# A change to a kernel

A Trainium2 kernel in raw Bass. Each change is traced through the code before it is run; then its result is given, and at the end why.

## The inputs

From the reference program:

~~~python
kernel_name = 'mk_vit_tower_cls_d2_tok_img256_r4_fed615'
~~~

The reference program's inputs, by name, type and shape:

~~~text
x: float32 [8, 64, 128, 64]
cls_tok: float32 [1, 1, 64]
L0_tok_W: float32 [64, 1152]
L0_attn_W_Q: float32 [64, 64]
L0_attn_W_K: float32 [64, 64]
L0_attn_W_V: float32 [64, 64]
L0_ffn_gate_w: float32 [64, 16]
L0_ffn_gate_b: float32 [16]
L0_ffn_w1: float32 [16, 64, 128]
L0_ffn_b1: float32 [16, 128]
L0_ffn_w2: float32 [16, 128, 64]
L0_ffn_b2: float32 [16, 64]
L0_ffn_gamma: float32 [64]
L0_ffn_beta: float32 [64]
L1_attn_W_qkv: float32 [192, 64]
L1_attn_b_qkv: float32 [192]
L1_attn_kln_w: float32 [16, 1, 4]
L1_attn_kln_b: float32 [16, 1, 4]
L1_attn_vln_w: float32 [16, 1, 4]
L1_attn_vln_b: float32 [16, 1, 4]
L1_attn_W_proj: float32 [64, 64]
L1_attn_b_proj: float32 [64]
L1_ffn_Wq_pk: float32 [64, 512]
L1_ffn_pk_keys: float32 [2, 64, 8, 32]
L1_ffn_Wq: float32 [64, 512]
L1_ffn_keys_table: float32 [32768, 64]
L1_ffn_values_table: float32 [32768, 64]
L1_ffn_Wo: float32 [512, 64]
~~~

## The kernel

This version passes the check below. Parts that the changes do not touch are left out, as marked.

~~~python
from contextlib import ExitStack
import numpy as np
import concourse.bass as bass
import concourse.mybir as mybir
from concourse.alu_op_type import AluOpType as ALU
F32 = mybir.dt.float32
F16 = mybir.dt.float16
BF16 = mybir.dt.bfloat16
ACT = mybir.ActivationFunctionType
AX_X = mybir.AxisListType.X
B, C_IN, T_IN, V_IN = 8, 64, 128, 64
D = 64
# ... lines 13 to 15 left out
P = 114
NI = 9
PAD = NI * P
G = NI * B
# ... lines 20 to 23 left out
H = 8
NK = 64
TOPK = 16
C3 = 3 * P
NC = G // 3
# ... lines 29 to 62 left out
class Chain:
    def __init__(self, eng, sem):
        self.eng, self.sem, self.n = eng, sem, 0
# ... lines 66 to 74 left out
    def restart(self):
        self.join()
        self.eng.sem_clear(self.sem)
        self.n = 0
def wait_alone(eng, sem, value, passed):
    eng.wait_ge(sem, value)
    eng.sem_inc(passed, 1)
# ... lines 82 to 86 left out
    def sem(name):
        return ctx.enter_context(nc.semaphore(phase + "_" + name))
    return sb, ps, sem
def embed(nc, t, d):
    with ExitStack() as ctx:
        sb, ps, sem = pool_of(ctx, nc, "embed")
# ... lines 93 to 101 left out
        s_x = [sem("x_in0"), sem("x_in1")]
        s_o = [sem("out_stored0"), sem("out_stored1")]
        s_ps, s_sb, s_passed = sem("tok_ps"), sem("tok_sb"), sem("waits_passed")
# ... lines 105 to 108 left out
        def _(sp):
# ... lines 110 to 122 left out
            with sp.Fori(0, B // 2) as i:
                ready = [sp.snap(i * 4 + 1), sp.snap(i * 4 + 3)]
                for k in range(2):
                    wait_alone(sp, s_ps, ready[k], s_passed)
                    sp.dma_start(xt[:, k, :, :, :], xv[i, k]).then_inc(s_x[k], 16)
        @block.tensor
        def _(pe):
# ... lines 130 to 136 left out
            pe.sem_inc(s_ps, 3)
            with pe.Fori(0, B // 2) as i:
                for k in range(2):
                    pe.wait_ge(s_x[k], (i + 1) * 16)
                    for half in range(2):
                        pe.wait_ge(s_sb, i * 4 + (2 * k + half + 1))
                        for vt in range(4):
                            n0 = 2 * (4 * half + vt)
                            for q in range(PATCH // 2):
                                xq = xt[:, k, q % 4, n0 + q // 4:n0 + q // 4 + 2, :].rearrange("p m v -> p (m v)")
                                mm = nc.tensor.matmul(psE[:, half, vt * D:(vt + 1) * D], xq, gw[:, q, :],
# ... lines 148 to 150 left out
        def _(dve):
# ... lines 152 to 154 left out
            dve.sem_inc(s_sb, 2)
            with dve.Fori(0, B // 2) as i:
# ... lines 157 to 163 left out
        def _(act):
            for k in range(2):
                act.sem_inc(s_o[k], 32)
            with act.Fori(0, B // 2) as i:
                for k in range(2):
                    act.wait_ge(s_sb, i * 4 + (2 * k + 4))
                    for n2 in range(2):
                        act.dma_start(h0[i, k, 1:SEQ, :].rearrange("(v vt two) o -> two v vt o", vt=8, two=2)[n2],
# ... lines 172 to 178 left out
def layer0_and_kv(nc, t, d, kvs):
    with ExitStack() as ctx:
        sb, ps, sem = pool_of(ctx, nc, "layer0")
# ... lines 182 to 220 left out
        s_c, s_load, s_store, s_passed = sem("consts_in"), sem("tile_in"), sem("tile_stored"), sem("waits_passed")
# ... lines 222 to 233 left out
        def _(sp):
# ... lines 235 to 239 left out
            for dst, src in loads:
                sp.dma_start(dst[:, :], src).then_inc(s_c, 16)
            sp.dma_start(w1[:, :, :], t["w1"]).then_inc(s_c, 16)
            sp.dma_start(w2[:, :, :], t["w2"]).then_inc(s_c, 16)
            with sp.Fori(0, NI) as i:
# ... lines 245 to 249 left out
                wait_alone(sp, s_kv, nxt, s_passed)
                wait_alone(sp, s_q3, nxt, s_passed)
# ... lines 252 to 255 left out
                wait_alone(sp, s_store, stored, s_passed)
        @block.tensor
        def _(pe):
            def to_T(src, into, n=B):
                for b in range(n):
                    mm = pe.transpose(into[0:src.shape[2], b // 4, (b % 4) * P:(b % 4 + 1) * P], src[:, b, :], ident[0:P, 0:P])
                return mm
            pe.wait_ge(s_c, 16 * 19)
            with pe.Fori(0, NI) as i:
                nxt = i + 1
                wait_alone(pe, s_xn, nxt, s_passed)
# ... lines 267 to 272 left out
                wait_alone(pe, s_qk, nxt, s_passed)
# ... lines 274 to 289 left out
                wait_alone(pe, s_x2, nxt, s_passed)
# ... lines 291 to 295 left out
                wait_alone(pe, s_gates, nxt, s_passed)
# ... lines 297 to 320 left out
                wait_alone(pe, s_x3, nxt, s_passed)
# ... lines 322 to 333 left out
        def _(act):
            act.wait_ge(s_c, 16 * 19)
            with act.Fori(0, NI) as i:
# ... lines 337 to 339 left out
                def copy_T(src, dst, s, rows=D):
                    for u in range(2):
                        ins = act.copy(dst[0:rows, u, :], src[0:rows, u, 0:HALF])
# ... lines 343 to 380 left out
        def _(dve):
# ... lines 382 to 386 left out
            c.restart()
            dve.wait_ge(s_c, 16 * 19)
            with dve.Fori(0, NI) as i:
# ... lines 390 to 412 left out
                for u in range(2):
                    src = psQ[0:P, u, :].rearrange("p (a e) -> p a e", e=32)
                    c.send(v.tensor_tensor(ra[:, 8 * u:8 * u + 8, :, :].rearrange("p a w e -> p (a w) e"), src,
                                           rope[:, 0, :].unsqueeze(1).to_broadcast([P, 16, 32]), ALU.mult))
                    c.send(v.tensor_tensor(rb[:, 8 * u:8 * u + 8, :, :].rearrange("p a w e -> p (a w) e"), src,
# ... lines 418 to 490 left out
                wait_alone(dve, s_kv, nxt, s_passed)
                c.restart()
def linear_attention(nc, t, d, kvs):
    with ExitStack() as ctx:
        sb, ps, sem = pool_of(ctx, nc, "linear")
# ... lines 496 to 503 left out
        s_c, s_load, s_store, s_passed = sem("consts_in"), sem("tile_in"), sem("tile_stored"), sem("waits_passed")
# ... lines 505 to 509 left out
        def _(sp):
            for dst, src in ((ident, t["ident"]), (headmask, t["headmask"]), (wp, t["wp3"]),
                             (bp, t["bp3"].to_broadcast([P, D]))):
                sp.dma_start(dst[:, :], src).then_inc(s_c, 16)
            with sp.Fori(0, NI) as i:
# ... lines 515 to 518 left out
                wait_alone(sp, s_xT, i + 1, s_passed)
                sp.dma_start(d["h2"][i], hb[:, :, :]).then_inc(s_store, 16)
                sp.dma_start(d["x4T"][:, 0:G * P].rearrange("o (i u n) -> i o u n", i=NI, u=2)[i], xT[:, :, :]).then_inc(s_store, 16)
                wait_alone(sp, s_store, i * 32 + 32, s_passed)
            sp.dma_start(d["x4T"][:, G * P:G * P + C3], xT[:, 0, 0:C3]).then_inc(s_store, 16)
            sp.wait_ge(s_store, NI * 32 + 16)
        @block.tensor
        def _(pe):
            pe.wait_ge(s_c, 64)
            pe.wait_ge(s_kvm, 1)
            with pe.Fori(0, NI) as i:
                nxt = i + 1
                wait_alone(pe, s_load, i * 64 + 64, s_passed)
# ... lines 532 to 540 left out
                wait_alone(pe, s_xn, nxt, s_passed)
# ... lines 542 to 545 left out
        def _(act):
            with act.Fori(0, NI) as i:
# ... lines 548 to 557 left out
        def _(dve):
# ... lines 559 to 561 left out
            dve.wait_ge(s_c, 64)
            v.tensor_tensor(kvs[:, :, :], kvs[:, :, :], headmask[:, :].unsqueeze(1).to_broadcast([D, B, D]),
                            ALU.mult).then_inc(s_kvm, 1)
            with dve.Fori(0, NI) as i:
# ... lines 566 to 586 left out
                v.tensor_tensor(xn[:, :, :], xn[:, :, :], std.unsqueeze(2).to_broadcast(full), ALU.mult).then_inc(s_xn, 1)
                c.restart()
KT = 32
LA = 4
UNITS_BEFORE = 16
UNITS = 32
FREE_AT = (2, 17, 22, 27)
def units_at(h, kt):
    if h >= 1 and kt == 7:
        return [("kv", h - 1)]
    if h >= 1 and kt == 12:
        return [("keysT", h - 1)]
    if kt not in FREE_AT:
        return []
    k = FREE_AT.index(kt)
    if h == 1:
        return [("query", k)]
    g = h // 6
    n = 4 * (h - (2, 6)[g]) + k
    if h in (2, 3, 6, 7) and n < 6:
        return [("score", n // 2, 2 * (n % 2) + g)]
    return []
FIRST_UNITS = [("query", k) for k in range(4)] + [("score", t, 2 * p + g) for g in range(2) for t in range(3) for p in range(2)]
LAST_UNITS = [("kv", H - 1), ("keysT", H - 1)]
STACK_AT = {4: 0, 9: 1, 14: 2}
ACT_BEHIND, DVE_BEHIND = 4, 3
PIECES = {1: "max0", 2: "max1", 4: "drop0", 5: "drop1", 7: "next0", 8: "next1", 10: "shift",
          12: "sums", 14: "smax", 15: "sdrop", 16: "snext", 18: "bound", 20: "parts", 27: "low", 29: "scale"}
def memory(nc, t, d, tab, s_tab):
    with ExitStack() as ctx:
        sb, ps, sem = pool_of(ctx, nc, "memory")
        ident, ident16 = sb("ident", [128, 128]), sb("ident16", [128, 128], F16)
        wqpk, pkeys = sb("wqpk", [D, 4, 128]), sb("pkeys", [128, 4, 4, NK])
        sel = sb("sel", [128, 2, 8, 128], F16)
        xT = sb("xT", [D, C3])
        qpk = sb("qpk", [128, 4, C3])
        sc = sb("sc", [P, 3, 2, H, NK])
        t16, tr = sb("t16", [P, 3, 2, TOPK]), sb("tr", [P, 3, 2, TOPK])
        tmp = sb("tmp", [P, 3, 2, NK])
        cand, ctmp = sb("cand", [P, 3, NCAND]), sb("ctmp", [P, 3, NCAND])
        c16, e16 = sb("c16", [P, 3, TOPK]), sb("e16", [P, 3, TOPK])
        thr = sb("thr", [P, 3, 3])
        rz = sb("rz", [P, 3])
        ab, lo32 = sb("ab", [P, 2, 3, NK]), sb("lo32", [P, 2, 3, NK])
        stk = sb("stk", [P, 2, 3, 5, 2, 32], F16)
        stack = sb("stack", [128, 2, 4, C3], F16)
        scale = sb("scale", [P, 4, 3])
        ew, ww = sb("ew", [128, 4, C3]), sb("ww", [128, 4, C3])
        kvT = sb("kvT", [128, C3])
        kvo = sb("kvo", [P, 2, 3, 2 * D])
        kT = sb("kT", [D, 2, C3])
        psS = ps("psS", [128, 4, 512])
        psKV = ps("psKV", [128, 2, 512])
        psT = ps("psT", [128, 4, 2, P], F16)
        psM = ps("psM", [128, 512])
        s_c, s_x, s_passed, s_id = sem("consts_in"), sem("chunk_in"), sem("waits_passed"), sem("ident16")
        s_sum, s_exp, s_weight = sem("sums"), sem("exps"), sem("weights")
        s_acc, s_kvT = sem("head_product"), sem("head_product_sb")
        s_unit, s_unit_used = sem("unit"), sem("unit_used")
        s_T, s_T_used = sem("stack_ps"), sem("stack_sb")
        s_sel_chain = sem("selection_chain")
        s_bound, s_ex, s_parts, s_hi, s_lo, s_stk = sem("bound"), sem("ex"), sem("parts"), sem("hi"), sem("lo"), sem("stk")
        s_kvo, s_kT = sem("kv_scaled"), sem("keysT_sb")
        s_stored = [sem("stored0"), sem("stored1")]
        block = ctx.enter_context(nc.Block())
        @block.sync
        def _(sp):
            sp.dma_start(ident[:, :], t["ident"]).then_inc(s_c, 16)
            sp.dma_start(wqpk[:, :, :], t["wqpk"].rearrange("d (k n) -> d k n", k=4)).then_inc(s_c, 16)
            sp.dma_start(sel[:, :, :, :], t["sel"].rearrange("r (o s m) -> r o s m", o=2, s=8)).then_inc(s_c, 16)
            sp.wait_ge(s_id, 1)
            for blk in range(4):
                for k in range(4):
                    sp.dma_start(pkeys[32 * k:32 * k + 32, blk, k, :],
                                 t["pkeys"][(4 * blk + k) * 32:(4 * blk + k + 1) * 32, :]).then_inc(s_c, 16)
            sp.dma_start(xT[:, :], d["x4T"][:, 0:C3]).then_inc(s_x, 16)
            for k in range(2):
                sp.sem_inc(s_stored[k], 32)
            sp.wait_ge(s_unit, 4)
            with sp.Fori(0, NC) as c:
# ... lines 667 to 674 stand in the diff
        @block.tensor
        def _(pe):
            def sums(c, n):
                h, kt = (n // KT) % H, n % KT
                v, q = kt // 8, kt % 8
                pe.matmul(psS[:, n % 4, 0:C3], sel[:, v % 2, q, :], stack[:, h % 2, v, :],
                          start=True, stop=True).then_inc(s_sum, 1)
            def unit(c, j, u):
                kind = u[0]
                pe.wait_ge(s_unit_used, c * UNITS + (UNITS_BEFORE + j) if not (type(c) is int) else UNITS_BEFORE + j)
                if kind == "query":
                    if type(c) is int:
                        pe.wait_ge(s_x, 16)
                    else:
                        pe.wait_ge(s_x, c * 16 + 32)
                    mm = pe.matmul(psM[:, 0:C3], wqpk[:, u[1], :], xT[:, :], start=True, stop=True)
                elif kind == "score":
                    _, ti, blk = u
                    mm = pe.matmul(psM[0:P, 0:4 * NK], qpk[:, blk, ti * P:(ti + 1) * P],
                                   pkeys[:, blk, :, :].rearrange("r k n -> r (k n)"), start=True, stop=True)
                elif kind == "kv":
                    wait_alone(pe, s_kvT, c * H + (u[1] + 1 + 2), s_passed)
                    for ti in range(3):
                        mm = pe.transpose(psM[0:P, ti * 128:(ti + 1) * 128], kvT[:, ti * P:(ti + 1) * P], ident[:, :])
                else:
                    wait_alone(pe, s_kvo, c * H + (u[1] + 1), s_passed)
                    for ti in range(3):
                        mm = pe.transpose(psM[0:D, ti * P:(ti + 1) * P], kvo[:, u[1] % 2, ti, 0:D], ident[0:P, 0:P])
                mm.then_inc(s_unit, 1)
            def turn(c, h, ti):
                one = type(c) is int
                if ti == 0:
                    if one:
                        pe.wait_ge(s_stk, h + 1)
                    else:
                        wait_alone(pe, s_stk, c * H + (h + 1), s_passed)
                if one:
                    if ti:
                        pe.wait_ge(s_T_used, 3 * h + ti)
                else:
                    wait_alone(pe, s_T_used, c * (3 * H) + (3 * h + ti), s_passed)
                for v in range(4):
                    mm = pe.transpose(psT[:, v, 0, :], stk[:, h % 2, ti, v:v + 2, :, :].rearrange("p v w e -> p (v w e)"),
                                      ident16[0:P, 0:P])
                mm.then_inc(s_T, 1)
            pe.wait_ge(s_c, 16 * 19)
            for j, u in enumerate(FIRST_UNITS):
                unit(0, j - UNITS_BEFORE, u)
            pe.wait_ge(s_id, 2)
            for ti in range(3):
                turn(0, 0, ti)
            pe.wait_ge(s_T_used, 3)
            for n in range(LA):
                sums(0, n)
            pe.wait_ge(s_tab, 16 * H)
            with pe.Fori(0, NC) as c:
                j = 0
                for h in range(H):
                    for kt in range(KT):
                        n = h * KT + kt
                        if kt == 0:
                            pe.wait_ge(s_kvT, c * H + (h + 1))
                        pe.wait_ge(s_weight, c * (H * KT) + (n + 1))
                        mm = pe.matmul(psKV[:, h % 2, 0:C3], tab[h][:, kt, :], ww[:, n % 4, :],
                                       start=(kt == 0), stop=(kt == KT - 1))
                        if kt == KT - 1:
                            mm.then_inc(s_acc, 1)
                        if kt == KT - LA:
                            pe.wait_ge(s_T_used, c * (3 * H) + 3 * (h + 2))
                        sums(c, n + LA)
                        for u in units_at(h, kt):
                            unit(c, j, u)
                            j += 1
                        if kt in STACK_AT:
                            turn(c, h + 1, STACK_AT[kt])
                for u in LAST_UNITS:
                    unit(c, j, u)
                    j += 1
                assert j == UNITS
        @block.scalar
        def _(act):
            def unit(c, j, u):
                kind = u[0]
                one = type(c) is int
                if kind == "kv":
                    return
                act.wait_ge(s_unit, UNITS_BEFORE + j + 1 if one else c * UNITS + (UNITS_BEFORE + j + 1))
                if kind == "query":
                    act.copy(qpk[:, u[1], :], psM[:, 0:C3]).then_inc(s_unit_used, 1)
                elif kind == "score":
# ... lines 765 to 770 left out
                else:
                    h = u[1]
                    act.wait_ge(s_stored[h % 2], c * (16 * H) + 32 * (h // 2 + 1))
                    act.copy(kT[:, h % 2, :], psM[0:D, 0:C3]).then_inc(s_kT, 1)
                    act.wait_ge(s_kT, c * H + (h + 1))
                    act.sem_inc(s_unit_used, 1)
# ... lines 777 to 790 left out
            def low(c, s):
# ... lines 792 to 794 left out
                src = ab[:, 0, :, 0:32]
                act.copy(stk[:, s % 2, :, 4, 0, :], src)
                act.mul(stk[:, s % 2, :, 4, 1, :], lo32[:, 0, :, 0:32], 2048.0).then_inc(s_stk, 1)
            act.sem_inc(s_kvT, 2)
# ... lines 799 to 806 left out
            with act.Fori(0, NC) as c:
                j = 0
                for h in range(H):
                    for kt in range(KT):
                        n = h * KT + kt
                        act.wait_ge(s_sum, c * (H * KT) + (n + 1))
                        act.activation(ew[:, n % 4, :], psS[:, n % 4, 0:C3], ACT.Exp).then_inc(s_exp, 1)
                        if h and kt == ACT_BEHIND + 1:
                            act.wait_ge(s_acc, c * H + h)
                            act.copy(kvT[:, :], psKV[:, (h - 1) % 2, 0:C3]).then_inc(s_kvT, 1)
                        for u in units_at(h, kt - ACT_BEHIND):
                            unit(c, j, u)
                            j += 1
                        if kt - ACT_BEHIND in STACK_AT:
                            from_turn(c, h + 1, STACK_AT[kt - ACT_BEHIND])
                        if kt == 23:
                            roots(c, h + 2)
                        if kt == 25:
                            high(c, h + 2)
                        if kt == 30:
                            low(c, h + 2)
                act.wait_ge(s_acc, c * H + H)
                act.copy(kvT[:, :], psKV[:, 1, 0:C3]).then_inc(s_kvT, 1)
# ... lines 830 to 833 left out
        def _(dve):
# ... lines 835 to 838 left out
            def piece(c, s, what):
                h = s % H
                one = type(c) is int
                rows = [(ti, w) for ti in range(3) for w in range(2)]
                ch.join()
                if what == "max0" and not one:
                    if s >= H:
                        wait_alone(dve, s_unit_used, c * UNITS + (UNITS_BEFORE + SCORES_A), s_passed)
                    elif s == 4:
                        wait_alone(dve, s_unit_used, c * UNITS + (UNITS_BEFORE + SCORES_B - UNITS), s_passed)
                if what in ("max0", "max1"):
                    for ti, w in rows[3 * int(what[-1]):][:3]:
                        ch.send(v.max(t16[:, ti, w, 0:8], sc[:, ti, w, h, :]))
                elif what in ("drop0", "drop1"):
                    for ti, w in rows[3 * int(what[-1]):][:3]:
                        ch.send(v.match_replace(tmp[:, ti, w, :], t16[:, ti, w, 0:8], sc[:, ti, w, h, :], -3.0e38))
                elif what in ("next0", "next1"):
                    for ti, w in rows[3 * int(what[-1]):][:3]:
                        ch.send(v.max(t16[:, ti, w, 8:16], tmp[:, ti, w, :]))
                elif what == "shift":
                    if not one:
                        wait_alone(dve, s_stk, c * H + s, s_passed)
                    elif s:
# ... lines 862 to 866 left out
                elif what == "sums":
# ... lines 868 to 870 left out
                        ch.send(v.tensor_tensor(dst, tr[:, :, 0, a:a + na].unsqueeze(3).to_broadcast([P, 3, na, nb]),
                                                tr[:, :, 1, 0:nb].unsqueeze(2).to_broadcast([P, 3, na, nb]), ALU.add))
                        o += na * nb
                elif what == "smax":
                    for ti in range(3):
                        ch.send(v.max(c16[:, ti, 0:8], cand[:, ti, :]))
                elif what == "sdrop":
                    for ti in range(3):
                        ch.send(v.match_replace(ctmp[:, ti, :], c16[:, ti, 0:8], cand[:, ti, :], -3.0e38))
                elif what == "snext":
                    for ti in range(3):
                        ch.send(v.max(c16[:, ti, 8:16], ctmp[:, ti, :]))
                elif what == "bound":
                    ch(v.tensor_scalar(thr[:, 0, :], c16[:, :, TOPK - 1], 1.0 + 2.0 ** -20, -(2.0 ** -16), ALU.mult, ALU.add))
                    ch(v.tensor_scalar(thr[:, 0, :], thr[:, 0, :], -87.0, None, ALU.max))
                    v.tensor_scalar(thr[:, 1, :], thr[:, 0, :], SHIFT, None, ALU.add).then_inc(s_bound, 1)
                    if one:
                        dve.wait_ge(s_bound, at(c, s))
                    else:
                        wait_alone(dve, s_bound, at(c, s), s_passed)
                elif what == "parts":
                    ch(v.tensor_tensor(ab[:, 0, :, :], ab[:, 0, :, :], thr[:, 1, :].unsqueeze(2).to_broadcast([P, 3, NK]), ALU.subtract))
                    if not one:
                        wait_alone(dve, s_T, c * (3 * H) + 3 * (s - 1), s_passed)
                    v.tensor_scalar(ab[:, :, :, :], ab[:, :, :, :], -30000.0, None, ALU.max).then_inc(s_parts, 1)
                elif what == "low":
                    if one:
                        dve.wait_ge(s_hi, at(c, s))
                    else:
                        wait_alone(dve, s_hi, at(c, s), s_passed)
                    for w in range(2):
                        ins = v.tensor_tensor(lo32[:, w, :, :].rearrange("p t (u e) -> p t u e", u=2),
                                              ab[:, w, :, :].rearrange("p t (u e) -> p t u e", u=2),
                                              stk[:, s % 2, :, w:w + 3:2, 0, :], ALU.subtract)
                    ins.then_inc(s_lo, 1)
                elif what == "scale":
                    if one:
                        dve.wait_ge(s_ex, at(c, s))
                    else:
                        wait_alone(dve, s_ex, at(c, s), s_passed)
                    ch(v.tensor_reduce(rz[:, :], e16[:, :, :], AX_X, ALU.add))
                    ch(v.reciprocal(rz[:, :], rz[:, :]))
                    ch.send(v.tensor_tensor(scale[:, s % 4, :], thr[:, 2, :], rz[:, :], ALU.mult))
            def unit(c, j, u):
                if u[0] != "kv":
                    return
                h = u[1]
                ch.join()
                dve.wait_ge(s_stored[h % 2], c * (16 * H) + 32 * (h // 2 + 1))
                dve.wait_ge(s_unit, c * UNITS + (UNITS_BEFORE + j + 1))
                v.tensor_tensor(kvo[:, h % 2, :, :], psM[0:P, 0:3 * 128].rearrange("p (t n) -> p t n", t=3),
                                scale[:, h % 4, :].unsqueeze(2).to_broadcast([P, 3, 128]), ALU.mult).then_inc(s_kvo, 1)
                dve.wait_ge(s_kvo, c * H + (h + 1))
                dve.sem_inc(s_unit_used, 1)
            v.memset(pkeys[:, :, :, :], 0.0).then_inc(s_id, 1)
            dve.wait_ge(s_c, 16 * 19)
            v.tensor_copy(ident16[:, :], ident[:, :]).then_inc(s_id, 1)
            dve.wait_ge(s_unit_used, UNITS_BEFORE)
            for s in range(2):
                for what in PIECES.values():
                    piece(0, s, what)
            ch.restart()
            with dve.Fori(0, NC) as c:
                j = 0
                for h in range(H):
                    for kt in range(KT):
                        n = h * KT + kt
                        dve.wait_ge(s_exp, c * (H * KT) + (n + 1))
                        v.scalar_tensor_tensor(ww[:, n % 4, :], psS[:, n % 4, 0:C3], -SHIFT, ew[:, n % 4, :],
                                               ALU.is_ge, ALU.mult).then_inc(s_weight, 1)
                        for u in units_at(h, kt - DVE_BEHIND):
                            unit(c, j, u)
                            j += 1
                        if kt in PIECES:
                            piece(c, h + 2, PIECES[kt])
                for u in LAST_UNITS:
                    unit(c, j, u)
                    j += 1
                ch.restart()
NU = NI * (NI // 3 + 1) // 2
# ... lines 951 to 984 stand in the diff
        NB = 4
        ident, ident_b = sb("ident", [128, 128]), sb("ident_b", [128, 128], BF16)
        causal, causal_b = sb("causal", [P, 2, P]), sb("causal_b", [P, 2, P], BF16)
        xb = sb("xb", [D, PAD])
        wq, wo = sb("wq", [D, NB, D]), sb("wo", [D + 1, NB, D + 1])
        kA, qA = sb("kA", [D + 1, NB, PAD]), sb("qA", [D + 1, 2, PAD])
        vA = sb("vA", [P, NB, NI, D + 1])
        mx, m3 = sb("mx", [P, NI, NI // 3]), sb("m3", [P, NI])
        nm = sb("nm", [P, NI, D + 1])
        ex = sb("ex", [P, 3, C3])
        oT = sb("oT", [D + 1, 2, C3])
        rz, yh = sb("rz", [P, 3]), sb("yh", [P, 3, D])
        y = sb("y", [P, NI, D])
        psA, psB, psO = ps("psA", [128, 2, 512]), ps("psB", [128, 2, 512]), ps("psO", [128, 2, 512])
# ... lines 999 to 1012 stand in the diff
            sp.dma_start(ident[:, :], t["ident"]).then_inc(s_c, 16)
# ... lines 1014 to 1032 stand in the diff
            set_one = Chain(pool, s_set)
            set_one(v.memset(kA[D:D + 1, :, :], 1.0))
            set_one(v.memset(vA[:, :, :, :], 1.0))
            set_one(v.memset(nm[:, :, :], 0.0))
            set_one(v.memset(wo[:, :, :], 0.0))
            set_one(v.memset(wo[D:D + 1, :, D:D + 1], 1.0))
            with pool.Fori(0, B) as b:
                pool.dma_start(y[:, :, :], d["h2"].rearrange("i p b o -> b p i o")[b]).then_inc(s_yin, 16)
                wait_alone(pool, s_yd, b * N_3 + N_3, s_passed)
                pool.dma_start(out[b, 0:(NI - 1) * P, :].rearrange("(i p) o -> p i o", p=P), y[:, 0:NI - 1, :]).then_inc(s_stored, 16)
                pool.dma_start(out[b, (NI - 1) * P:SEQ, :], y[0:P - 1, NI - 1, :]).then_inc(s_stored, 16)
                wait_alone(pool, s_stored, b * 32 + 32, s_passed)
        @block.tensor
        def _(pe):
# ... lines 1047 to 1062 stand in the diff
                            pe.wait_ge(s_neg, b * N_3 + (3 * h + u + 1))
                            for ti in range(3):
                                mm = pe.matmul(psM[0:D + 1, ti * P:(ti + 1) * P], nm[:, 3 * u + ti, :], ident[0:P, 0:P],
                                               start=True, stop=True)
                        mm.then_inc(s_misc, 1)
# ... lines 1068 to 1074 stand in the diff
                        mm = pe.matmul(psA[0:P, n % 2, 0:cols], qA[0:D, k, i * P:(i + 1) * P],
                                       kA[0:D, w, kc * C3:kc * C3 + cols], start=True, stop=not diag)
                        if diag:
                            mm = pe.matmul(psA[0:P, n % 2, cols - P:cols], ident_b[0:P, 0:P], causal_b[:, 0, :],
                                           start=False, stop=True)
                        mm.then_inc(s_row, 1)
# ... lines 1081 to 1087 stand in the diff
                        diag = j >= 3 * qc
                        mm = pe.matmul(psB[0:P, n % 2, 0:cols], kA[:, w, j * P:(j + 1) * P],
                                       qA[:, k, i0 * P:(3 * qc + 3) * P], start=True, stop=not diag)
                        if diag:
                            mm = pe.matmul(psB[0:P, n % 2, 0:P], ident_b[0:P, 0:P], causal_b[:, 1, :], start=False, stop=True)
                        mm.then_inc(s_col, 1)
                    elif kind == "pv":
                        j, qc = COL_UNITS[u]
                        m = 3 * h + qc
                        if j == 0:
                            pe.wait_ge(s_oT, b * N_3 + (m + 1))
                        pe.wait_ge(s_exp, b * N_U + (n + 3))
                        i0 = max(j, 3 * qc)
                        cols = (3 * qc + 3 - i0) * P
                        pe.matmul(psO[0:D + 1, m % 2, C3 - cols:C3], vA[:, w, j, :], ex[:, n % 3, 0:cols],
                                  start=(j == 0), stop=(j == 3 * qc + 2)).then_inc(s_pv, 1)
                    else:
                        m = 3 * h + u
                        pe.wait_ge(s_y_used, b * N_3 + (m + 1))
                        pe.wait_ge(s_oT, b * N_3 + (m + 3))
                        for ti in range(3):
# ... lines 1109 to 1132 stand in the diff
                        cols = (3 * qc + 3 - max(j, 3 * qc)) * P
                        act.wait_ge(s_col, b * N_U + (n + 1))
                        act.wait_ge(s_pv, b * N_U + (n + 1))
                        act.activation(ex[:, n % 3, 0:cols], psB[0:P, n % 2, 0:cols], ACT.Exp).then_inc(s_exp, 1)
                    elif kind == "out":
                        m = 3 * h + u
# ... lines 1139 to 1144 stand in the diff
            v = nc.vector
            dve.wait_ge(s_c, 32)
            v.tensor_copy(ident_b[:, :], ident[:, :]).then_inc(s_bf, 1)
            v.tensor_copy(causal_b[:, :, :], causal[:, :, :]).then_inc(s_bf, 1)
            dve.sem_inc(s_row_used, 2)
# ... lines 1150 to 1156 stand in the diff
                        i, kc = ROW_UNITS[u]
                        cols = min(3, i + 1 - 3 * kc) * P
                        dve.wait_ge(s_row, b * N_U + (n + 1))
                        v.tensor_reduce(mx[:, i, kc:kc + 1], psA[0:P, n % 2, 0:cols], AX_X, ALU.max).then_inc(s_row_used, 1)
                        if i % 3 == 2 and kc == i // 3:
                            r = i // 3
                            tiles = slice(3 * r, 3 * r + 3)
# ... lines 1164 to 1170 stand in the diff
                        tiles = slice(3 * u, 3 * u + 3)
                        dve.wait_ge(s_y, b * N_3 + (m + 3))
                        if h == 0 and u == 0:
                            dve.wait_ge(s_yin, b * 16 + 16)
                        yv = psY[0:P, 0:3 * (D + 1)].rearrange("p (t e) -> p t e", t=3)
                        c(v.reciprocal(rz[:, :], yv[:, :, D]))
                        v.tensor_tensor(yh[:, :, :], yv[:, :, 0:D], rz[:, :].unsqueeze(2).to_broadcast([P, 3, D]),
                                        ALU.mult).then_inc(s_y_used, 1)
                        dve.wait_ge(s_y_used, b * N_3 + (m + 2))
                        if m:
                            dve.wait_ge(s_yd, b * N_3 + m)
                        v.tensor_tensor(y[:, tiles, :], y[:, tiles, :], yh[:, :, :], ALU.add).then_inc(s_yd, 1)
# ... lines 1183 to 1188 stand in the diff
    for h in range(H):
        for kt in range(KT):
            for u in units_at(h, kt):
                n += 1
                if u[0] == "score":
                    last[u[2] % 2] = n
    return last[0], last[1]
SCORES_A, SCORES_B = count_units()
def lay_out(a):
    def c(x):
        return np.ascontiguousarray(x)
    o = {}
    o["x"] = lay_out_x(a["x"])
    o["cls_tok"] = c(a["cls_tok"][0])
    o["L0_tok_W"] = c(a["L0_tok_W"].reshape(D, 2, PATCH // 2 + 1, C_IN).transpose(1, 2, 3, 0).reshape(18, C_IN * D))
    eo = np.concatenate([np.arange(0, D, 2), np.arange(1, D, 2)])
    o["wqk"] = c(np.concatenate([a["L0_attn_W_Q"][:, eo], a["L0_attn_W_K"][:, eo]], 1))
    o["wv"] = c(a["L0_attn_W_V"])
    o["gate_w"], o["gate_b"] = c(a["L0_ffn_gate_w"]), c(a["L0_ffn_gate_b"][None])
    o["w1"], o["b1"] = c(a["L0_ffn_w1"].transpose(1, 0, 2)), c(a["L0_ffn_b1"].T)
    o["w2"], o["b2"] = c(a["L0_ffn_w2"].transpose(1, 0, 2)), c(a["L0_ffn_b2"])
    o["ln_g"], o["ln_b"] = c(a["L0_ffn_gamma"][None]), c(a["L0_ffn_beta"][None])
    w = a["L1_attn_W_qkv"].reshape(16, 3, 4, D)
    bq = a["L1_attn_b_qkv"].reshape(16, 3, 4)
    o["wq3"] = c(w[:, 0].reshape(D, D).T)
    o["wkv3"] = c(w[:, 1:].transpose(1, 0, 2, 3).reshape(2 * D, D).T)
    o["bq3"] = c(bq[:, 0].reshape(D, 1))
    o["bkv3"] = c(bq[:, 1:].transpose(1, 0, 2).reshape(1, 2 * D))
    for k, n in (("hln_w", "w"), ("hln_b", "b")):
        o[k] = c(np.concatenate([a["L1_attn_kln_" + n].reshape(1, D), a["L1_attn_vln_" + n].reshape(1, D)], 1))
    o["wp3"], o["bp3"] = c(a["L1_attn_W_proj"].T), c(a["L1_attn_b_proj"][None])
    o["wqpk"] = c(a["L1_ffn_Wq_pk"])
    keys = a["L1_ffn_pk_keys"].transpose(0, 2, 3, 1)
    o["pkeys"] = c(keys.reshape(2 * H * 32, NK))
    o["wq"] = c(a["L1_ffn_Wq"].reshape(D, H, D).transpose(1, 0, 2))
    o["wo"] = c(a["L1_ffn_Wo"].reshape(H, D, D))
    tab = np.concatenate([a["L1_ffn_keys_table"], a["L1_ffn_values_table"]], 1)
    tab = tab.reshape(H, 2, 8, 4, 2, 32, 2 * D)
    tab = np.stack([tab[:, 0, :, :, 0], tab[:, 0, :, :, 1], tab[:, 1, :, :, 1], tab[:, 1, :, :, 0]], 1)
    o["table"] = c(tab.transpose(3, 4, 0, 1, 2, 5).reshape(128, H, KT, 2 * D))
    return o
def build(nc, t, out):
# ... lines 1231 to 1237 stand in the diff
        tab = [ctx.enter_context(nc.sbuf_tensor(f"table{h}", [128, KT, 2 * D], F32)) for h in range(H)]
        s_tab = ctx.enter_context(nc.semaphore("table_in"))
        with nc.Block() as block:
            @block.gpsimd
            def _(pool):
                for h in range(H):
                    pool.dma_start(tab[h][:, :, :], t["table"][:, h, :, :]).then_inc(s_tab, 16)
        embed(nc, t, d)
        layer0_and_kv(nc, t, d, kvs)
        linear_attention(nc, t, d, kvs)
        memory(nc, t, d, tab, s_tab)
    attention(nc, t, d, out)
def kernel(**inputs):
    from concourse import bacc, bass_utils
    arrays = {**lay_out({k: np.asarray(v) for k, v in inputs.items()}), **constants()}
    nc = bacc.Bacc("TRN2", target_bir_lowering=False, num_devices=1)
    t = {k: nc.dram_tensor(f"in_{k}_dram", a.shape, mybir.dt.from_np(a.dtype), kind="ExternalInput").ap()
         for k, a in arrays.items()}
    out = nc.dram_tensor("out_dram", (B, SEQ, D), F32, kind="ExternalOutput").ap()
    build(nc, t, out)
    result = bass_utils.run_bass_kernel_spmd(nc, [{f"in_{k}_dram": a for k, a in arrays.items()}], core_ids=[0])
    return result.results[0]["out_dram"]
~~~

## The check

Each version is built for the chip and then run in the instruction-level simulator with its race detector on. The run must end, and the outputs must be finite and agree with the reference within bounds. A version can fail by a data race, a semaphore race, a deadlock, NaN or inf, wrong values, a read of memory that it has not written, or a refusal by the build. The simulator fills memory that was never written with NaN and refuses most reads of bytes that still belong to an earlier tile.

## Change 1, to the kernel above

~~~diff
--- before.py
+++ after.py
@@ -667,8 +667,8 @@
                 sp.dma_start(xT[:, :], d["x4T"].rearrange("o (c n) -> c o n", n=C3)[c + 1]).then_inc(s_x, 16)
                 for h in range(H):
                     wait_alone(sp, s_kT, c * H + (h + 1), s_passed)
-                    sp.dma_start(d["KT"][h].rearrange("o (c n) -> c o n", n=C3)[c], kT[:, h % 2, :]).then_inc(s_stored[h % 2], 16)
-                    sp.dma_start(d["V"][h].rearrange("(c t) p o -> c p t o", t=3)[c], kvo[:, h % 2, :, D:2 * D]
+                    sp.dma_start(d["KT"][h, :, 0:G * P].rearrange("o (c n) -> c o n", n=C3)[c], kT[:, h % 2, :]).then_inc(s_stored[h % 2], 16)
+                    sp.dma_start(d["V"][h, 0:G].rearrange("(c t) p o -> c p t o", t=3)[c], kvo[:, h % 2, :, D:2 * D]
                                  ).then_inc(s_stored[h % 2], 16)
             for k in range(2):
                 sp.wait_ge(s_stored[k], 32 + 32 * NC * H // 2)
@@ -951,34 +951,31 @@
 ROW_UNITS = [(i, kc) for i in range(NI) for kc in range(i // 3 + 1)]
 COL_UNITS = [(j, qc) for qc in range(NI // 3) for j in range(3 * qc + 3)]
 def attention_order():
-    o = [("query", 0, k) for k in range(3)] + [("row", 0, u) for u in range(NU)]
-    o += [("turn", 0, 0), ("turn", 0, 1), ("col", 0, 0), ("col", 0, 1)]
+    first = [("query", 0, k) for k in range(3)] + [("row", 0, u) for u in range(NU)]
+    first += [("turn", 0, 0), ("turn", 0, 1), ("col", 0, 0), ("col", 0, 1)]
+    o = []
     for h in range(H):
         rows = 0
         for u in range(NU):
             o.append(("pv", h, u))
-            if u == 2 or u == 8 or u == NU - 1:
-                last = ("out", h, (2, 8, NU - 1).index(u))
             if u in (3, 9):
-                o.append(last)
-            if u + 2 < NU:
-                o.append(("col", h, u + 2))
-            elif h + 1 < H:
-                o.append(("col", h + 1, u + 2 - NU))
+                o.append(("out", h, (3, 9).index(u)))
+            o.append(("col", h + (u + 2) // NU, (u + 2) % NU))
+            if u < 3:
+                o.append(("query", h + 1, u))
             if u == 4:
                 o.append(("turn", h, 2))
-            if h + 1 < H:
-                if u < 3:
-                    o.append(("query", h + 1, u))
-                while rows < min(NU, u * 6 // 5):
-                    o.append(("row", h + 1, rows))
-                    rows += 1
-                if u in (8, 12):
-                    o.append(("turn", h + 1, (8, 12).index(u)))
-        o.append(last)
-    return o
-def misc_at(order, what):
-    return [o for o in order if o[0] in ("query", "turn")].index(what)
+            while rows < min(NU, u * 6 // 5):
+                o.append(("row", h + 1, rows))
+                rows += 1
+            if u in (8, 12):
+                o.append(("turn", h + 1, (8, 12).index(u)))
+        o.append(("out", h, 2))
+    return first, o
+def misc_at(kind, h, u):
+    if kind == "query":
+        return u if h == 0 else 6 * h - 1 + u
+    return 6 * h + 3 + u if u < 2 else 6 * (h + 1) + 2
 def attention(nc, t, d, out):
     with ExitStack() as ctx:
         sb, ps, sem = pool_of(ctx, nc, "attn")
@@ -999,14 +996,14 @@
         psM, psY = ps("psM", [128, 512]), ps("psY", [128, 512])
         s_c, s_set, s_bf, s_passed = sem("consts_in"), sem("buffers_set"), sem("bf16_set"), sem("waits_passed")
         s_in = [sem(f"head_in{k}") for k in range(NB)]
-        s_x, s_q, s_done = sem("x_in"), sem("queries_made"), sem("head_done")
+        s_pad, s_x, s_q, s_done = sem("pad_written"), sem("x_in"), sem("queries_made"), sem("head_done")
         s_misc, s_misc_used = sem("misc"), sem("misc_used")
         s_row, s_row_used, s_neg = sem("row"), sem("row_used"), sem("maxima")
         s_col, s_exp, s_pv = sem("col"), sem("exps"), sem("pv")
         s_o, s_oT, s_y, s_y_used = sem("o"), sem("oT"), sem("y"), sem("y_used")
         s_yin, s_yd, s_stored, s_chain = sem("y_in"), sem("y_done"), sem("stored"), sem("dve_chain")
         block = ctx.enter_context(nc.Block())
-        order = attention_order()
+        first, order = attention_order()
         N_U, N_3, N_M = H * NU, 3 * H, 6 * H
         @block.sync
         def _(sp):
@@ -1014,19 +1011,28 @@
             sp.dma_start(causal[:, :, :], t["causal"]).then_inc(s_c, 16)
             sp.wait_ge(s_set, 5)
             sp.sem_inc(s_done, NB)
-            sp.sem_inc(s_q, 1)
+            sp.dma_start(d["KT"][0, :, G * P:], d["KT"][0, :, 0:P]).then_inc(s_pad, 16)
+            sp.dma_start(d["V"][0, G:G + 1], d["V"][0, 0:1]).then_inc(s_pad, 16)
+            sp.wait_ge(s_pad, 32)
+            def load_x(b, ahead):
+                src = d["x4T"][:, ahead * P:(ahead + G) * P].rearrange("o (i b p) -> b o i p", b=B, p=P)
+                sp.dma_start(xb[:, :].rearrange("o (i p) -> o i p", p=P), src[b]).then_inc(s_x, 16)
+            def load_head(b, ahead, h, w):
+                kt = d["KT"][h, :, ahead * P:(ahead + G) * P].rearrange("o (i b p) -> b o i p", b=B, p=P)
+                sp.dma_start(kA[0:D, w, :].rearrange("o (i p) -> o i p", p=P), kt[b]).then_inc(s_in[w], 16)
+                vt = d["V"][h, ahead:ahead + G].rearrange("(i b) p o -> b p i o", b=B)
+                sp.dma_start(vA[:, w, :, 0:D], vt[b]).then_inc(s_in[w], 16)
+                sp.dma_start(wq[:, w, :], t["wq"][h]).then_inc(s_in[w], 16)
+                sp.dma_start(wo[0:D, w, 0:D], t["wo"][h]).then_inc(s_in[w], 16)
+            load_x(0, 0)
+            load_head(0, 0, 0, 0)
             with sp.Fori(0, B) as b:
-                wait_alone(sp, s_q, b * H + 1, s_passed)
-                sp.dma_start(xb[:, :].rearrange("o (i p) -> o i p", p=P),
-                             d["x4T"][:, 0:G * P].rearrange("o (i b p) -> b o i p", b=B, p=P)[b]).then_inc(s_x, 16)
-                for h in range(H):
-                    k = h % NB
+                for h in range(1, H + 1):
+                    if h == H:
+                        wait_alone(sp, s_q, b * H + H, s_passed)
+                        load_x(b, 1)
                     wait_alone(sp, s_done, b * H + (h + 1), s_passed)
-                    sp.dma_start(kA[0:D, k, :].rearrange("o (i p) -> o i p", p=P),
-                                 d["KT"][h].rearrange("o (i b p) -> b o i p", b=B, p=P)[b]).then_inc(s_in[k], 16)
-                    sp.dma_start(vA[:, k, :, 0:D], d["V"][h].rearrange("(i b) p o -> b p i o", b=B)[b]).then_inc(s_in[k], 16)
-                    sp.dma_start(wq[:, k, :], t["wq"][h]).then_inc(s_in[k], 16)
-                    sp.dma_start(wo[0:D, k, 0:D], t["wo"][h]).then_inc(s_in[k], 16)
+                    load_head(b, h // H, h % H, h % NB)
         @block.gpsimd
         def _(pool):
             v = nc.gpsimd
@@ -1047,16 +1053,14 @@
             pe.wait_ge(s_c, 32)
             pe.wait_ge(s_set, 5)
             pe.wait_ge(s_bf, 2)
-            with pe.Fori(0, B) as b:
-                misc = 0
+            def steps(b, order):
                 for kind, h, u in order:
                     k, w, n = h % 2, h % NB, h * NU + u
                     if kind in ("query", "turn"):
-                        wait_alone(pe, s_misc_used, b * N_M + (misc + 1), s_passed)
-                        misc += 1
+                        wait_alone(pe, s_misc_used, b * N_M + (misc_at(kind, h, u) + 1), s_passed)
                         if kind == "query":
                             if u == 0:
-                                wait_alone(pe, s_x, b * 16 + 16, s_passed)
+                                wait_alone(pe, s_x, b * 16 + 16 * (1 + h // H), s_passed)
                                 wait_alone(pe, s_in[w], b * (64 * H // NB) + 64 * (h // NB + 1), s_passed)
                             mm = pe.matmul(psM[0:D, 0:C3], wq[:, w, :], xb[:, u * C3:(u + 1) * C3], start=True, stop=True)
                         else:
@@ -1068,7 +1072,7 @@
                     elif kind == "row":
                         i, kc = ROW_UNITS[u]
                         if u < 3 or u in (3, 9):
-                            pe.wait_ge(s_misc_used, b * N_M + (misc_at(order, ("query", h, i // 3)) + 2))
+                            pe.wait_ge(s_misc_used, b * N_M + (misc_at("query", h, i // 3) + 2))
                         pe.wait_ge(s_row_used, b * N_U + (n + 1))
                         cols = min(3, i + 1 - 3 * kc) * P
                         diag = kc == i // 3
@@ -1081,7 +1085,7 @@
                     elif kind == "col":
                         j, qc = COL_UNITS[u]
                         if u in (0, 3, 9):
-                            pe.wait_ge(s_misc_used, b * N_M + (misc_at(order, ("turn", h, qc)) + 2))
+                            pe.wait_ge(s_misc_used, b * N_M + (misc_at("turn", h, qc) + 2))
                         pe.wait_ge(s_exp, b * N_U + (n + 1))
                         i0 = max(j, 3 * qc)
                         cols = (3 * qc + 3 - i0) * P
@@ -1109,24 +1113,24 @@
                             mm = pe.matmul(psY[0:P, ti * (D + 1):(ti + 1) * (D + 1)], oT[:, m % 2, ti * P:(ti + 1) * P],
                                            wo[:, w, :], start=True, stop=True)
                         mm.then_inc(s_y, 1)
+            steps(0, first)
+            with pe.Fori(0, B) as b:
+                steps(b, order)
         @block.scalar
         def _(act):
             act.sem_inc(s_exp, 2)
             act.sem_inc(s_misc_used, 1)
             act.sem_inc(s_oT, 2)
-            with act.Fori(0, B) as b:
-                misc = 0
+            def steps(b, order):
                 for kind, h, u in order:
                     k, n = h % 2, h * NU + u
                     if kind == "query":
-                        act.wait_ge(s_misc, b * N_M + (misc + 1))
-                        misc += 1
+                        act.wait_ge(s_misc, b * N_M + (misc_at(kind, h, u) + 1))
                         act.mul(qA[0:D, k, u * C3:(u + 1) * C3], psM[0:D, 0:C3], D ** -0.5).then_inc(s_misc_used, 1)
                         if u == 2:
                             act.sem_inc(s_q, 1)
                     elif kind == "turn":
-                        act.wait_ge(s_misc, b * N_M + (misc + 1))
-                        misc += 1
+                        act.wait_ge(s_misc, b * N_M + (misc_at(kind, h, u) + 1))
                         act.copy(qA[D:D + 1, k, u * C3:(u + 1) * C3], psM[D:D + 1, 0:C3]).then_inc(s_misc_used, 1)
                     elif kind == "col":
                         j, qc = COL_UNITS[u]
@@ -1139,6 +1143,9 @@
                         act.wait_ge(s_pv, b * N_U + (h * NU + (3, 9, NU)[u] + 3))
                         act.wait_ge(s_y, b * N_3 + (m + 1))
                         act.copy(oT[:, m % 2, :], psO[0:D + 1, m % 2, 0:C3]).then_inc(s_oT, 1)
+            steps(0, first)
+            with act.Fori(0, B) as b:
+                steps(b, order)
         @block.vector
         def _(dve):
             c = Chain(dve, s_chain)
@@ -1150,7 +1157,7 @@
             dve.sem_inc(s_y_used, 1)
             dve.sem_inc(s_pv, 3)
             dve.sem_inc(s_y, 2)
-            with dve.Fori(0, B) as b:
+            def steps(b, order):
                 for kind, h, u in order:
                     k, n = h % 2, h * NU + u
                     if kind == "row":
@@ -1164,7 +1171,7 @@
                             dve.wait_ge(s_row_used, b * N_U + (n + 3))
                             c(v.tensor_reduce(m3[:, tiles], mx[:, tiles, 0:r + 1], AX_X, ALU.max))
                             if h:
-                                dve.wait_ge(s_misc, b * N_M + (misc_at(order, ("turn", h - 1, r)) + 1))
+                                dve.wait_ge(s_misc, b * N_M + (misc_at("turn", h - 1, r) + 1))
                             v.tensor_scalar(nm[:, tiles, D], m3[:, tiles], -1.0, None, ALU.mult).then_inc(s_neg, 1)
                     elif kind == "out":
                         m = 3 * h + u
@@ -1183,6 +1190,10 @@
                         if u == 2:
                             dve.wait_ge(s_yd, b * N_3 + (m + 1))
                             dve.sem_inc(s_done, 1)
+            steps(0, first)
+            c.restart()
+            with dve.Fori(0, B) as b:
+                steps(b, order)
                 c.restart()
 def count_units():
     n, last = 0, {}
@@ -1231,7 +1242,7 @@
     d = {}
     for name, shape in (("gw", [PATCH, C_IN * D]), ("h0", [B, PAD, D]), ("h1", [NI, P, B, D]), ("x3", [NI, P, B, D]),
                         ("x3T", [NI, D, 2, HALF]), ("q3T", [NI, D, 2, HALF]), ("h2", [NI, P, B, D]),
-                        ("x4T", [D, (NC + 1) * C3]), ("KT", [H, D, G * P]), ("V", [H, G, P, D])):
+                        ("x4T", [D, (NC + 1) * C3]), ("KT", [H, D, (G + 1) * P]), ("V", [H, G + 1, P, D])):
         d[name] = nc.dram_tensor("scratch_" + name, shape, F32, kind="Internal").ap()
     with ExitStack() as ctx:
         kvs = ctx.enter_context(nc.sbuf_tensor("kv_sums", [D, B, D], F32))
~~~

### Trace

1. Hunk list.
 - memory SP stores: `d["KT"][h, :, 0:G * P]` and `d["V"][h, 0:G]` slice the enlarged scratch.
 - `attention_order` returns `first` and a wrapping `o` whose labels reach head 8. `misc_at` becomes a formula.
 - New semaphore `s_pad`, two DRAM-to-DRAM copies, and `load_x` and `load_head` with `ahead`. The SP loop covers h=1..8, and the start increment of `s_q` is gone.
 - PE, ACT and DVE bodies become `steps(b, order)`, called once on `first` and then in the loop. DVE gets an extra `c.restart()`.
 - `KT` is now [H, D, (G+1)*P] and `V` is [H, G+1, P, D].

2. Shapes. G = 72, P = 114, C3 = 342, NC = 24, NU = 18. The KT slice has 8208 columns = 24·342, and the V slice has 72 = 24·3 tiles. The memory stores keep their meaning.

3. Does the loop order keep the misc numbering? `first` holds query 0,0..2, turn 0,0 and turn 0,1. The formula gives 0, 1, 2, 3, 4. In the body for h=0: query(1,0..2) at u=0,1,2 gives 5, 6, 7; turn(0,2) at u=4 gives 6·1+2 = 8; turn(1,0) at u=8 gives 9; turn(1,1) at u=12 gives 10. For h=7: query(8,·) 47, 48, 49; turn(7,2) 50; turn(8,0) 51; turn(8,1) 52. Batch b=1 starts with query(1,0) = 48+5 = 53. The sequence is gapless with N_M = 48, so the PE wait `+ 1` (start value 1) and the ACT wait `s_misc ... + 1` stay exact.

4. Do the unit counters join at the wrap? Col 8,0 and 8,1 have n = 144 and 145. 144 is divisible by 2 and 3, so `psB[n%2]` and `ex[n%3]` match labels 0 and 1 of the next batch. After them `s_exp` is 2 + 144b + 146; the next `pv(0,0)` waits 144(b+1)+3 = 144b+147, met by the exp of col 8,0. ACT waits `s_pv` at 144b+145 for that exp, which is 3 plus the pvs through n=141, so the old user of that `ex` slot is done. `psA` follows `s_row_used` the same way. `psO` and `oT` use m%2 with 24 per batch, which is even.

5. Are all rows of head h+1 issued inside head h? At u=15, 15·6//5 = 18. Turn(h+1,0) at u=8 needs rows 0..2, with 9 issued by u=8; turn(h+1,1) at u=12 needs rows 3..8, with 14 issued. Turn(h,2) sits in the next head at u=4. Cols 3 and 9 are issued at u=1 and u=7, after turns 1 and 2. `s_neg` for turn(8,0) is 24b+25, the first maximum of the next head. No engine waits on something later in its own list.

6. `nm` being overwritten: DVE waits for turn(h-1,r). For h=8, r=2 this is 48b+51, turn(7,2), issued at u=4 before the final rows at u=15. For h=1, r=2 it is 48b+9, met by turn(0,2) at index 8. Head 0 in `first` has only the memset before it, and PE and SP wait `s_set` 5; DVE's first `nm` write follows `s_row`, whose matmuls follow PE's `s_set` wait.

7. Is `xb` reloaded too early? Without the start increment, `s_q` counts query groups alone. Head 8b+7's queries bring it to 8b+8, and SP waits `b * H + H` before `load_x(b, 1)`. ACT reached that increment only after waiting `s_misc` for the last query matmul, so PE had finished reading. Query(8,0) waits `s_x` at 16b+32, supplied by load b+2 of the sequence. At b=7 that is 144 = 9 loads·16. Heads 1..7 wait 16b+16, and the next load cannot be issued until head 7's queries are past. The wait selects no partial DMA.

8. Head buffers, numbering heads g = 8b+h: SP waits `s_done` ≥ g+1 with a start of 4, so heads through g-4 are finished. w = g%4 was last used by g-4. For h=8, b=0: the wait is 9, heads 0..4 are done, and buffer 0 is free. `s_in[0]` for label 8 is awaited at 128b+192 = 128(b+1)+64. Four increments of 16 per load give exactly that, and the next load of the buffer cannot start before this wait has passed. The fully landed count is awaited, as the Trainium skill's DMA page requires.

9. A circular wait through SP? Load 7 needs head 3 done, then `s_q` needs head 7's queries, issued in head 6, which need only load 7. Load 8 then needs head 4 done. Query 8 is in head 7, whose predecessors need neither the new x nor load 8. The cycle does not close.

10. The last shift, b=7, ahead=1, touches blocks i·8+8 up to block 72. For x4T this is columns 72P..73P, inside (NC+1)·C3 = 75P, and linear attention writes `G * P:G * P + C3`. For KT and V only head 0 is read with ahead=1, since `h // H` is 1 only at h=8 and `h % H` is 0. `d["KT"][0, :, G * P:]` and `d["V"][0, G:G + 1]` are written from block 0, and `sp.wait_ge(s_pad, 32)` lies before every load. The memory phase's SP waits both `s_stored` totals before its end, so the sources have landed. Source and destination ranges are disjoint. The skill's page on DMA says only the completion semaphore orders such pairs, and that wait is present.

11. The surplus head after b=7: data are finite real blocks with their own maxima and the causal mask. Its products feed no pv or out. Its 3 queries, 18 rows, 2 turns and 2 cols are answered by ACT and DVE, which run the same list. SP's last load is awaited by query(8,0).

12. DVE chain: `first` uses `c(...)` three times; `c.restart()` joins, clears and zeroes n before the loop, so each trip starts from zero. The `s_yin` and `s_yd` waits on the y path keep their b-based counts, and no out appears in `first` or under label 8. `out` positions 3, 9 and end equal the old ones.

13. qA reuse: query(h+1) writes k of head h-1, whose last col was issued at that head's u=15, before the query matmul that ACT waits for. This also holds across the batch boundary with label 8 as k=0.

14. Forecast: no count, buffer or bound was found open. The riskiest new access is the ahead-by-one head load reading the padded block, closed by `sp.wait_ge(s_pad, 32)`, together with the buffer-0 reuse closed by `wait_alone(sp, s_done, b * H + (h + 1), s_passed)`. The version should pass.

Verdict before the run: it passes the check (chance of passing: 88 in 100).

### Result

The version passed the check.

## Why change 1 passed

A near version failed with a semaphore race:

~~~text
SemaphoreRace: SP (I-6900) increments semaphore 184:attn_consts_in from 32 to 48 and is not ordered after DVE (I-10224)'s wait for it >= 32, which can be met by SP (I-6896) (incremented it to 16), SP (I-6897) (incremented it to 32) and also by SP (I-6897) (incremented it to 32) and this update: on hardware the wait may pass after either.
~~~

From that version to this one:

~~~diff
--- before.py
+++ after.py
@@ -997,5 +997,5 @@
         s_c, s_set, s_bf, s_passed = sem("consts_in"), sem("buffers_set"), sem("bf16_set"), sem("waits_passed")
         s_in = [sem(f"head_in{k}") for k in range(NB)]
-        s_x, s_q, s_done = sem("x_in"), sem("queries_made"), sem("head_done")
+        s_pad, s_x, s_q, s_done = sem("pad_written"), sem("x_in"), sem("queries_made"), sem("head_done")
         s_misc, s_misc_used = sem("misc"), sem("misc_used")
         s_row, s_row_used, s_neg = sem("row"), sem("row_used"), sem("maxima")
@@ -1012,7 +1012,7 @@
             sp.wait_ge(s_set, 5)
             sp.sem_inc(s_done, NB)
-            sp.dma_start(d["KT"][0, :, G * P:], d["KT"][0, :, 0:P]).then_inc(s_c, 16)
-            sp.dma_start(d["V"][0, G:G + 1], d["V"][0, 0:1]).then_inc(s_c, 16)
-            sp.wait_ge(s_c, 64)
+            sp.dma_start(d["KT"][0, :, G * P:], d["KT"][0, :, 0:P]).then_inc(s_pad, 16)
+            sp.dma_start(d["V"][0, G:G + 1], d["V"][0, 0:1]).then_inc(s_pad, 16)
+            sp.wait_ge(s_pad, 32)
             def load_x(b, ahead):
                 src = d["x4T"][:, ahead * P:(ahead + G) * P].rearrange("o (i b p) -> b o i p", b=B, p=P)
~~~

The change adds two DRAM-to-DRAM copies into the pad block of `d["KT"]` and `d["V"]`. Block 72 is read only by `load_head(b, h // H, h % H, h % NB)` when h = H and b = 7, and `sp.wait_ge(s_pad, 32)` stands before every load.

The easiest place to break was the semaphore those copies increment. In the near version they used `s_c`, which also counts the loads of `ident` and `causal`. Those two bring it to 32, the value that DVE awaits with `dve.wait_ge(s_c, 32)` before it copies both to bf16. The message says that SP (I-6900) raises `attn_consts_in` from 32 to 48 without being ordered after DVE (I-10224)'s wait; I-6900 is likely the `KT` pad copy, which is not named. `sp.wait_ge(s_set, 5)` before it shows only that Pool's memsets finished, not that DVE's wait passed or that the loads of `ident` and `causal` landed.

The rule comes from the message: an increment that could also meet a wait must be ordered after that wait, or after the increments that the wait counted. The Trainium skill's page on DMA gives the hardware side: two DMAs in flight on one semaphore can fill its count before the first has landed. Here `s_pad` belongs to the two copies alone, its only printed wait takes the full 32, and `s_c` gets nothing after 32.

The trace in hindsight. Step 10 decided it: it bounds block 72 and puts `sp.wait_ge(s_pad, 32)` before its readers. It stops short of asking why the copies need their own semaphore instead of `s_c`, which is what the near version's race shows; the reasons for the pass are therefore incomplete.

Step 5 is false in "Turn(h,2) sits in the next head at u=4": `o.append(("turn", h, 2))` puts it in pass h itself; it is the rows of head h that stand in pass h-1. Its conclusion holds, since col 9 is issued at u=7 of the same pass.

The pass agrees with the counts in steps 3, 4, 7 and 8.

To carry over. When a change adds DMAs to a phase, check that their semaphore is not one on which another engine still waits for a lower total, unless the new increments are ordered after those which that wait counts; a wait on an unrelated semaphore in between does not by itself order the new increment after that wait or after those increments.
